# A change to a kernel

A Trainium2 kernel in raw Bass. Each change is traced through the code before it is run; then its result is given, and at the end why.

## The inputs

From the reference program:

~~~python
kernel_name = 'mk_xattn_ffn_d2_seqx_r8_992da3'
~~~

The reference program's inputs, by name, type and shape:

~~~text
x: float32 [128, 64, 128]
ctx_1024: float32 [128, 64, 128]
itok_BxS2_0_2047: int32 [128, 64]
mask_SxS2_bk1: bool [64, 64]
mask_BxS2_bf0: bool [128, 64]
L0_xattn_Wq: float32 [128, 128]
L0_xattn_bq: float32 [128]
L0_xattn_Wk: float32 [128, 128]
L0_xattn_bk: float32 [128]
L0_xattn_Wv: float32 [128, 128]
L0_xattn_bv: float32 [128]
L0_xattn_Wo: float32 [128, 128]
L0_xattn_bo: float32 [128]
L0_ffn_Wg: float32 [128, 8]
L0_ffn_W1: float32 [8, 128, 512]
L0_ffn_W2: float32 [8, 512, 128]
L1_xattn_Wq: float32 [128, 128]
L1_xattn_bq: float32 [128]
L1_xattn_Wk: float32 [128, 128]
L1_xattn_bk: float32 [128]
L1_xattn_Wv: float32 [128, 128]
L1_xattn_bv: float32 [128]
L1_xattn_Wo: float32 [128, 128]
L1_xattn_bo: float32 [128]
L1_ffn_W_fc: float32 [512, 128]
L1_ffn_W_proj: float32 [128, 512]
~~~

## The kernel

This version passes the check below. Parts that the changes do not touch are left out, as marked.

~~~python
from contextlib import ExitStack
import concourse.bass as bass
from concourse import mybir
ALU = mybir.AluOpType
ACT = mybir.ActivationFunctionType
AX = mybir.AxisListType
F32 = mybir.dt.float32
BF16 = mybir.dt.bfloat16
U8 = mybir.dt.uint8
U32 = mybir.dt.uint32
P = 128
BATCH, SEQ, DIM = 128, 64, 128
HEADS, HEAD = 16, 8
TOKENS = BATCH * SEQ
TILES = 4
CHUNK = TILES * P
CHUNKS = TOKENS // CHUNK
# ... lines 18 to 21 left out
EXPERTS, FF = 8, 512
FC = FF // P
SCALE = HEAD ** -0.5
EPS = 1e-5
MASKED = -3.0e38
TOP = 2
ROWS = 256
HALF_ROWS = ROWS // P
BLOCKS = (TOP * TOKENS + EXPERTS * (ROWS - 1)) // ROWS
REGION = TOKENS
# ... lines 32 to 37 stand in the diff
    with ctx:
        def sb(name, shape, dt=F32):
            return ctx.enter_context(nc.sbuf_tensor(name, shape, dt))
        def sem(name):
            return ctx.enter_context(nc.semaphore(name))
        bank = [ctx.enter_context(nc.psum_tensor(f"bank{i}", [P, 512], F32)) for i in range(8)]
        x = sb("x", [P, CHUNKS * TILES, DIM])
        ident = sb("ident", [P, P])
        identb = sb("identb", [P, P], BF16)
        head_mask = sb("head_mask", [P, HH])
        lower = sb("lower", [P, EXPERTS, EXPERTS])
        before = sb("before", [P, P])
        beforeb = sb("beforeb", [P, P], BF16)
        onesb = sb("onesb", [P, P], BF16)
        region = sb("region", [P, EXPERTS])
# ... lines 53 to 60 left out
        w_gate = sb("w_gate", [P, EXPERTS])
        w12 = sb("w12", [P, 2, EXPERTS, FF])
        w_fc = sb("w_fc", [P, FF])
        w_proj = sb("w_proj", [P, FC, DIM])
# ... lines 65 to 77 stand in the diff
        xT = sb("xT", [P, CHUNK])
        ctx_in = [sb(f"ctx_in{i}", [P, TILES, DIM]) for i in range(2)]
# ... lines 80 to 87 left out
        probsT = [sb(f"probsT{i}", [P, 4, P]) for i in range(2)]
# ... lines 89 to 94 stand in the diff
        rank = sb("rank", [P, TILES, EXPERTS])
        chosen = sb("chosen", [P, TOP, TILES, EXPERTS])
        selected = sb("selected", [P, TILES, EXPERTS], BF16)
        seen = sb("seen", [P, EXPERTS], BF16)
# ... lines 99 to 104 stand in the diff
        gexp = sb("gexp", [P, TILES, EXPERTS])
        top_exp = sb("top_exp", [P, TOP, TILES])
        row = sb("row", [P, TOP, TILES])
        to_row = sb("to_row", [P, TOP, TILES], U32)
        rows_to = sb("rows_to", [P, TOP, TILES], U32)
        row_of = sb("row_of", [P, CHUNKS, TOP * TILES])
# ... lines 111 to 113 left out
        weight_of = sb("weight_of", [P, CHUNKS, TOP * TILES])
        counts = sb("counts", [P, EXPERTS])
# ... lines 116 to 123 left out
        block_info = sb("block_info", [P, 3])
        block_row = sb("block_row", [1, P], U32)
        block_expert = sb("block_expert", [1, P], U32)
# ... lines 127 to 129 left out
        zeros = sb("zeros", [P, DIM])
# ... lines 131 to 146 left out
        by_expert = nc.dram_tensor("by_expert", (SCRATCH, DIM), F32).ap()
        results = nc.dram_tensor("results", (BLOCKS * ROWS, DIM), F32).ap()
        s_first = sem("s_first")
        s_const = sem("s_const")
        s_x = [sem(f"s_x{i}") for i in range(2)]
        s_out = [sem(f"s_out{i}") for i in range(2)]
        s_setup = sem("s_setup")
# ... lines 154 to 157 left out
        A = [dict() for _ in range(2)]
        for l in range(2):
            for name in ("ctx_in0", "ctx_in1", "ctx_turned", "x_turned", "k_made", "q_made", "v_made", "scores",
                         "turned", "pv", "o_turned", "wo", "ctx_evac", "x_evac", "k_evac", "k_ready", "q_ready",
# ... lines 162 to 168 stand in the diff
        F = {n: sem(f"sf_{n}") for n in ("stats", "rstd", "xhat", "spikes", "count",  "x_turned", "x_evac", "hidden", "relu", "square", "y", "y_evac",
                                         "out")}
        block = ctx.enter_context(nc.Block())
        def tiles_of(t, c):
            return [t[:, bass.ds(c * TILES + j, 1), :].rearrange("p a d -> p (a d)") for j in range(TILES)]
# ... lines 174 to 180 stand in the diff
                sp.dma_start(dst, src, **how).then_inc(landed[0], 16)
            landed = [s_first]
            const(ident[:, :], d["ident"])
            const(head_mask[:, :], d["head_mask"])
            sp.dma_start(ctx_in[0][:, :, :], ctx_d[:, 0:TILES, :]).then_inc(A[0]["ctx_in0"], 16)
            sp.dma_start(x[:, 0:TILES, :], x_d[:, 0:TILES, :]).then_inc(s_x[0], 16)
# ... lines 187 to 216 left out
            with sp.Fori(0, CHUNKS // 2 - 1) as i:
                for p in range(2):
                    c = 2 * i + p
                    sp.wait_ge(s_x[p], 16 * (i + 1))
                    sp.dma_start(chunk_of(x, c + 2), chunk_of(x_d, c + 2)).then_inc(s_x[p], 16)
# ... lines 222 to 232 stand in the diff
                if turned is not None:
                    sp.wait_ge(E["turned"], turned)
# ... lines 235 to 257 left out
            for p in range(2):
                sp.wait_ge(s_out[p], 16 * (CHUNKS // 2))
        @block.vector
        def _(dve):
            dve.memset(q_masked[:, :, :, :], 0.0)
            for p in range(2):
# ... lines 264 to 270 stand in the diff
                    dve.memset(v_ext[p][64 * h2:64 * h2 + 64, :, :, h2 * (HEAD + 1) + HEAD], 1.0)
            dve.wait_ge(s_first, N_FIRST)
            dve.tensor_copy(identb[:, :], ident[:, :]).then_inc(s_setup, 1)
            def make_masks():
                dve.wait_ge(s_const, N_CONST)
# ... lines 276 to 283 left out
            def add_expert(c, slot, p, i):
                if slot == 0:
                    dve.wait_ge(E[f"gathered{p}"], 16 * TOP * TILES * (i + 1))
                for j, t in enumerate(tiles_of(x, c)):
                    k = slot * TILES + j
                    w = weight_of[:, bass.ds(c, 1), k:k + 1].rearrange("p a b -> p (a b)")
                    last = dve.scalar_tensor_tensor(out=t, in0=y_in[p][:, k, :], scalar=w, in1=t,
# ... lines 291 to 303 stand in the diff
                    dve.wait_ge(s["scores"], HALVES * c + u + 1)
# ... lines 305 to 310 left out
                def shift(u):
# ... lines 312 to 335 left out
                def residual(c, p):
                    dve.wait_ge(s["wo"], c + 1)
# ... lines 338 to 345 stand in the diff
                            invert_sums(c - 1, 3)
                        if u == 4:
                            invert_sums(c, 0)
                        if u == 6:
                            invert_sums(c, 1)
                        dve.drain()
                        mask_top(u)
                        shift(u)
                        if before is not None:
                            normalise()
                        if u == 2 and not first:
                            residual(c - 1, 1 - p)
                        if u == 0 and not last:
                            if l == 0:
                                dve.wait_ge(s_x[1 - p], 16 * i)
# ... lines 361 to 368 stand in the diff
                            mask_k(c + 1, 1 - p, (range(4, 6), range(6, 7), range(7, 8))[u - 3])
# ... lines 370 to 375 stand in the diff
                    dve.wait_ge(s_x[0], 16)
                take_stats(0)
# ... lines 378 to 482 stand in the diff
                              .broadcast_to([P, EXPERTS, n]), each(counts, n), ALU.is_lt)
            dve.tensor_tensor(tail[:, :, :], tail_rows[:, :, :], halves(counts), ALU.add)
# ... lines 485 to 496 left out
            dve.tensor_tensor(tail_to[:, :, :], tail[:, :, :], unused[:, :, :], ALU.add).then_inc(R["tails"], 1)
# ... lines 498 to 519 left out
            dve.tensor_scalar(block_info[:, 1:2], block_info[:, 1:2], 1.0 / REGION, None, ALU.mult)
            dve.drain()
# ... lines 522 to 529 stand in the diff
            for e in reversed(range(1, EXPERTS)):
                dve.tensor_scalar(moved_by[:, :, :], row_of[:, :, :], float(e * REGION), moved[:, e - 1:e],
# ... lines 532 to 535 left out
            dve.tensor_copy(result_row[:, :, :], row_of[:, :, :]).then_inc(R["result_rows"], 1)
# ... lines 537 to 622 left out
            finish(CHUNKS - 1, 1, CHUNKS // 2 - 1)
# ... lines 624 to 656 stand in the diff
                    gather(0, 0, True)
                    gather(1, 1, True)
# ... lines 659 to 685 stand in the diff
                    pool.indirect_dma_start(by_expert[:, :], bass.IndirectOffsetOnAxis(
                        ap=tail_to[:, k, e:e + 1], axis=0), zeros[:, :], None).then_inc(R["zeroed"], 16)
            def gather(c, p, first):
                if not first:
                    pool.wait_ge(E["added"], c - 1)
                rows = result_row[:, bass.ds(c, 1), :].rearrange("p a k -> p (a k)")
# ... lines 692 to 703 left out
# ... lines 704 to 715 stand in the diff
                s = A[l]
                def take_ctx(c):
                    act.wait_ge(s["ctx_turned"], c + 1)
                    copy(ctxT[:, :], bank[5][:, :]).then_inc(s["ctx_evac"], 1)
# ... lines 720 to 735 left out
                def take_x(c):
                    act.wait_ge(s["x_turned"], c + 1)
                    copy(xT[:, :], bank[5][:, :]).then_inc(s["x_evac"], 1)
# ... lines 739 to 759 left out
# ... lines 760 to 772 stand in the diff
                        norm(c + 1, s)
                    exponent(c, 3)
                    take_o(c, 0, 5)
                    if not last:
                        mask_k(c + 1, 1 - p, range(0, 2))
                    exponent(c, 4)
                    if not last:
                        take_x(c + 1)
                        mask_k(c + 1, 1 - p, range(2, 3))
                    exponent(c, 5)
                    if not last:
                        take_v(c + 1, 1 - p)
                    take_o(c, 1, 5)
                    if not last:
                        mask_k(c + 1, 1 - p, range(3, 4))
                    exponent(c, 6)
                    if not last:
# ... lines 790 to 795 stand in the diff
                mask_k(0, 0, range(HH // 2))
# ... lines 797 to 807 stand in the diff
                act.wait_ge(s["x_turned"], c + 1)
                copy(xT[:, :], bank[4][:, :]).then_inc(s["x_evac"], 1)
# ... lines 810 to 828 stand in the diff
# ... lines 829 to 892 left out
        def _(pe):
            pe.wait_ge(s_first, N_FIRST)
            pe.wait_ge(s_setup, 1)
            def turn(dst, src, done):
# ... lines 897 to 902 stand in the diff
# ... lines 903 to 961 left out
                def turn_o(c, j, b):
                    pe.wait_ge(s["o_norm"], TILES * c + j + 1)
                    pe.transpose(bank[b][:, 0:P], o_norm[:, :], ident[:, :]).then_inc(s["o_turned"], 1)
                def project_o(c, j, first=False):
                    if j == 0 and not first:
                        pe.wait_ge(s["residual"], c)
                    pe.wait_ge(s["o_evac"], TILES * c + j + 1)
# ... lines 969 to 975 stand in the diff
                            scores(c, p, u + 2)
                        if u == 0 and not first:
                            turn_o(c - 1, 3, 6)
                        if u == 1:
# ... lines 980 to 995 stand in the diff
                            weigh(c, p, 3)
                        if u == 5:
                            if not last:
                                make_v(c + 1)
                                pe.wait_ge(s["x_evac"], c + 2)
                            turn_o(c, 1, 5)
                            weigh(c, p, 4)
                        if u == 6:
                            project_o(c, 1)
                            if not last:
                                make_q(c + 1)
                            weigh(c, p, 5)
                        if u == 7:
                            if not last:
                                scores(c + 1, 1 - p, 0)
                                pe.wait_ge(s["v_ready"], c + 2)
                            turn_o(c, 2, 6)
                            weigh(c, p, 6)
                            if not last:
                                scores(c + 1, 1 - p, 1)
                            project_o(c, 2)
                            weigh(c, p, 7)
                pe.matmul(bank[7][:, 0:DIM], b_v[l][:, :].broadcast_to([P, P]), wo, start=True, stop=True)\
                  .then_inc(s["bias"], 1)
# ... lines 1020 to 1023 left out
# ... lines 1024 to 1070 stand in the diff
                pe.wait_ge(E[f"in{p}"], 16 * (i + 1))
# ... lines 1072 to 1190 left out
        "region": np.tile(np.arange(EXPERTS, dtype=np.float32) * REGION, (P, 1)),
# ... lines 1192 to 1205 left out
~~~

## The check

Each version is built for the chip and then run in the instruction-level simulator with its race detector on. The run must end, and the outputs must be finite and agree with the reference within bounds. A version can fail by a data race, a semaphore race, a deadlock, NaN or inf, wrong values, a read of memory that it has not written, or a refusal by the build. The simulator fills memory that was never written with NaN and refuses most reads of bytes that still belong to an earlier tile.

## Change 1, to the kernel above

~~~diff
--- before.py
+++ after.py
@@ -32,6 +32,8 @@
 SPARE = EXPERTS * REGION
 UNUSED = SPARE + ROWS
 SCRATCH = UNUSED + EXPERTS * ROWS
+RING = 4
+LOOPS = (CHUNKS - 4) // RING
 STEPS, BETA, THRESHOLD = 5, 0.9, 1.0
 def program(nc, d):
     ctx = ExitStack()
@@ -65,13 +67,13 @@
         pad_words = sb("pad_words", [P, CHUNKS * TILES, SEQ // 4], U32)
         attn_words = sb("attn_words", [P, SEQ // 4], U32)
         mask_add = sb("mask_add", [P, CHUNKS * TILES, SEQ], BF16)
-        stats = sb("stats", [P, TILES, 6])
-        meanvar = sb("meanvar", [P, TILES, 2])
+        stats = [sb(f"stats{i}", [P, TILES, 6]) for i in range(2)]
+        meanvar = [sb(f"meanvar{i}", [P, TILES, 2]) for i in range(2)]
         var = sb("var", [P, TILES])
         eps = sb("eps", [P, TILES])
-        shift = sb("shift", [P, TILES])
+        shift = [sb(f"shift{i}", [P, TILES]) for i in range(2)]
         power = sb("power", [P, TILES])
-        rstd = sb("rstd", [P, TILES])
+        rstd = [sb(f"rstd{i}", [P, TILES]) for i in range(2)]
         square = sb("square", [P, TILES])
         x_bias = [sb(f"x_bias{i}", [P, TILES, DIM]) for i in range(2)]
         xhat = sb("xhat", [P, TILES, DIM])
@@ -89,6 +91,8 @@
         rsum = sb("rsum", [P, HEADS])
         o_norm = sb("o_norm", [P, DIM])
         oT = sb("oT", [P, P])
+        routed = [sb(f"routed{i}", [P, TILES, DIM]) for i in range(RING)]
+        routedT = sb("routedT", [P, CHUNK])
         logits = sb("logits", [P, TILES, EXPERTS])
         above = sb("above", [P, TILES, EXPERTS, EXPERTS])
         equal = sb("equal", [P, TILES, EXPERTS, EXPERTS])
@@ -99,6 +103,7 @@
         tile_sum = sb("tile_sum", [P, EXPERTS])
         place = sb("place", [P, TILES, EXPERTS])
         picked = sb("picked", [P, TOP, TILES, EXPERTS])
+        picked_exp = sb("picked_exp", [P, TOP, TILES, EXPERTS])
         top = sb("top", [P, TILES])
         gsum = sb("gsum", [P, TILES])
         ssum = sb("ssum", [P, TILES])
@@ -162,7 +167,7 @@
                          "exp", "o_evac", "stats", "rstd", "xhat", "x_bias", "sub", "o_norm", "v_ready", "residual", "bias"):
                 A[l][name] = sem(f"s{l}_{name}")
         R = {n: sem(f"sr_{n}") for n in ("stats", "rstd", "xhat", "x_turned", "x_evac", "gate", "dist", "gexp",
-                                         "selected", "place", "rows", "scattered", "seen", "counts",
+                                         "logits", "selected", "place", "placed", "rows", "rows_taken", "scattered", "seen", "counts",
                                          "tails", "zeroed", "info", "turned_info", "table", "result_rows")}
         E = {n: sem(f"se_{n}") for n in ("in0", "in1", "turned", "evac", "w1", "w2", "hidden", "relu", "y", "out",
                                          "stored0", "stored1", "gathered0", "gathered1", "added")}
@@ -174,7 +179,7 @@
         def chunk_of(t, c):
             return t[:, bass.ds(c * TILES, TILES), :]
         N_FIRST = 16 * (2 + 4 + 4 + 1 + 1)
-        N_CONST = 16 * (4 + 4 + 1 + 1 + 4 + 12 + 1)
+        N_CONST = 16 * (4 + 4 + 1 + 1 + 4 + 12)
         @block.sync
         def _(sp):
             def const(dst, src, **how):
@@ -222,11 +227,11 @@
                     sp.wait_ge(A[0]["ctx_turned"], c + 1)
                     sp.dma_start(ctx_in[p][:, :, :], chunk_of(ctx_d, c + 2)).then_inc(A[0][f"ctx_in{p}"], 16)
             sp.wait_ge(s_setup, 1)
-            const(by_expert[SPARE:SPARE + ROWS, :].rearrange("(n p) d -> p n d", p=P),
-                  zeros[:, :].rearrange("p (a d) -> p a d", a=1).broadcast_to([P, HALF_ROWS, DIM]))
-            sp.wait_ge(s_const, N_CONST)
+            sp.dma_start(by_expert[SPARE:SPARE + ROWS, :].rearrange("(n p) d -> p n d", p=P),
+                  zeros[:, :].rearrange("p (a d) -> p a d", a=1).broadcast_to([P, HALF_ROWS, DIM]))\
+              .then_inc(R["zeroed"], 16)
             sp.wait_ge(R["scattered"], 16 * TOP * TILES * CHUNKS)
-            sp.wait_ge(R["zeroed"], 16 * HALF_ROWS * EXPERTS)
+            sp.wait_ge(R["zeroed"], 16 * (HALF_ROWS * EXPERTS + 1))
             sp.wait_ge(R["table"], 1)
             rows = [sp.alloc_register(f"load_row{i}") for i in range(2)]
             def load_block(p, r, turned):
@@ -264,7 +269,7 @@
                 dve.memset(v_ext[p][:, :, :, :], 0.0)
             dve.memset(zeros[:, :], 0.0)
             dve.memset(onesb[:, :], 1.0)
-            dve.memset(seen[:, :], 0.0)
+            dve.memset(seen[:, :], 0.0).then_inc(R["seen"], 1)
             dve.drain()
             for p in range(2):
                 for h2 in range(2):
@@ -291,13 +296,71 @@
                                                     op0=ALU.mult, op1=ALU.add)
                 if slot == TOP - 1:
                     last.then_inc(E["added"], 1)
-            def take_stats(c):
+            def take_stats(c, n=0):
                 for j, t in enumerate(tiles_of(x, c)):
-                    dve.bn_stats(stats[:, j, :], t)
-            def mean_var(done):
+                    dve.bn_stats(stats[n][:, j, :], t)
+            def mean_var(done, n=0):
                 for j in range(TILES):
-                    last = dve.bn_aggr(meanvar[:, j, :], stats[:, j, :])
+                    last = dve.bn_aggr(meanvar[n][:, j, :], stats[n][:, j, :])
                 last.then_inc(done, 1)
+            full = [P, TILES, EXPERTS, EXPERTS]
+            top_full = [P, TOP, TILES, EXPERTS]
+            def split(t):
+                return t.rearrange("p (a j) e -> p a j e", a=1).broadcast_to(top_full)
+            def choose(c):
+                dve.wait_ge(R["gate"], c + 1)
+                dve.tensor_copy(logits[:, :, :], bank[7][:, 0:TILES * EXPERTS].rearrange("p (j e) -> p j e", j=TILES))\
+                   .then_inc(R["logits"], 1)
+                yield
+                dve.tensor_reduce(top[:, :], logits[:, :, :], AX.X, ALU.max)
+                other = logits[:, :, :].rearrange("p j (a e) -> p j a e", a=1).broadcast_to(full)
+                own = logits[:, :, :].rearrange("p j (e a) -> p j e a", a=1).broadcast_to(full)
+                low = lower[:, :, :].rearrange("p (a e) f -> p a e f", a=1).broadcast_to(full)
+                dve.tensor_tensor(above[:, :, :, :], other, own, ALU.is_gt)
+                dve.tensor_tensor(equal[:, :, :, :], other, own, ALU.is_equal)
+                yield
+                t = top[:, :].rearrange("p (j a) -> p j a", a=1).broadcast_to([P, TILES, EXPERTS])
+                dve.tensor_tensor(gexp[:, :, :], logits[:, :, :], t, ALU.subtract).then_inc(R["dist"], 1)
+                dve.tensor_tensor(equal[:, :, :, :], equal[:, :, :, :], low, ALU.mult)
+                yield
+                dve.tensor_tensor(above[:, :, :, :], above[:, :, :, :], equal[:, :, :, :], ALU.add)
+                yield
+                dve.tensor_reduce(rank[:, :, :], above[:, :, :, :], AX.X, ALU.add)
+                yield
+                dve.tensor_scalar(selected[:, :, :], rank[:, :, :], TOP - 0.5, None, ALU.is_lt)\
+                   .then_inc(R["selected"], 1)
+                for k in range(TOP):
+                    dve.tensor_scalar(chosen[:, k, :, :], rank[:, :, :], float(k), None, ALU.is_equal)
+                yield
+            def find_rows(c):
+                first_row = region[:, :].rearrange("p (a e) -> p a e", a=1).broadcast_to([P, TILES, EXPERTS])
+                dve.wait_ge(R["place"], c + 1)
+                dve.tensor_tensor(place[:, :, :], bank[5][:, 0:TILES * EXPERTS].rearrange("p (j e) -> p j e", j=TILES),
+                                  first_row, ALU.add).then_inc(R["placed"], 1)
+                dve.tensor_reduce(tile_sum[:, :], selected[:, :, :].rearrange("p j e -> p e j"), AX.X, ALU.add)
+                dve.wait_ge(R["gexp"], c + 1)
+                dve.tensor_reduce(gsum[:, :], gexp[:, :, :], AX.X, ALU.add)
+                dve.tensor_tensor(picked_exp[:, :, :, :], chosen[:, :, :, :], split(gexp[:, :, :]), ALU.mult)
+                yield
+                dve.tensor_tensor(seen[:, :], seen[:, :], tile_sum[:, :], ALU.add).then_inc(R["seen"], 1)
+                dve.tensor_tensor(picked[:, :, :, :], chosen[:, :, :, :], split(place[:, :, :]), ALU.mult)
+                dve.tensor_reduce(top_exp[:, :, :], picked_exp[:, :, :, :], AX.X, ALU.add)
+                yield
+                dve.tensor_reduce(row[:, :, :], picked[:, :, :, :], AX.X, ALU.add)
+                dve.scalar_tensor_tensor(out=ssum[:, :], in0=gsum[:, :], scalar=1e-9, in1=top_exp[:, 0, :],
+                                         op0=ALU.mult, op1=ALU.add)
+                yield
+                dve.wait_ge(R["rows_taken"], c + 1)
+                dve.tensor_copy(to_row[:, :, :], row[:, :, :]).then_inc(R["rows"], 1)
+                dve.tensor_copy(row_of[:, bass.ds(c, 1), :], row[:, :, :].rearrange("p (a k) j -> p a (k j)", a=1))
+                dve.tensor_tensor(ssum[:, :], ssum[:, :], top_exp[:, 1, :], ALU.add)
+                yield
+                dve.reciprocal(ssum[:, :], ssum[:, :])
+                yield
+                r = ssum[:, :].rearrange("p (a j) -> p a j", a=1).broadcast_to([P, TOP, TILES])
+                w = weight_of[:, bass.ds(c, 1), :].rearrange("p a (k j) -> p (a k) j", k=TOP)
+                dve.tensor_tensor(w, top_exp[:, :, :], r, ALU.mult)
+                yield
             def attention(l):
                 s = A[l]
                 def top_score(c, u):
@@ -338,8 +401,12 @@
                     dve.wait_ge(s["x_bias"], c + 1)
                     dve.tensor_tensor(chunk_of(x, c), bank[7][:, :].rearrange("p (j d) -> p j d", j=TILES),
                                       x_bias[p][:, :, :], ALU.add).then_inc(s["residual"], 1)
-                def chunk(c, i, p, first, last, ahead):
+                def chunk(c, i, p, first, last, ahead, back):
                     top_score(c, 0)
+                    if l == 0 and back >= 3:
+                        finding = find_rows(c - 3)
+                    if l == 0 and back >= 2:
+                        choosing = choose(c - 2)
                     for u in range(HALVES):
                         before = (u - 4) // 2 if u in (4, 6) else 3 if u == 0 and not first else None
                         if u == 0 and not first:
@@ -361,8 +428,16 @@
                             take_stats(c + 1)
                         if u == 1 and not last:
                             mean_var(s["stats"])
+                        if l == 0 and back >= 3 and u < 6:
+                            next(finding)
+                        if l == 0 and back >= 1 and u == 3:
+                            take_stats(c - 1, 1)
+                        if l == 0 and back >= 1 and u == 4:
+                            mean_var(R["stats"], 1)
                         if u + 1 < HALVES:
                             top_score(c, u + 1)
+                        if l == 0 and back >= 2 and u >= 3 and u < 7:
+                            next(choosing)
                         if l == 1 and u in (5, 6) and ahead is not None:
                             add_expert(c + 2, u - 5, p, ahead)
                         if u in (3, 4, 5) and not last:
@@ -370,6 +445,10 @@
                     invert_sums(c, 2)
                     dve.drain()
                     normalise()
+                    if l == 0 and back >= 2:
+                        next(choosing)
+                        dve.drain()
+                        next(choosing)
                 dve.wait_ge(s["bias"], 1)
                 dve.tensor_tensor(b_o[l][:, :], b_o[l][:, :], bank[7][:, 0:DIM], ALU.add).then_inc(s["bias"], 1)
                 if l == 0:
@@ -378,105 +457,46 @@
                 dve.drain()
                 mean_var(s["stats"])
                 mask_k(0, 0, range(HH // 2, HH))
-                chunk(0, 1, 0, True, False, 1)
-                with dve.Fori(0, CHUNKS // 2 - 2) as i:
-                    for p in range(2):
-                        chunk(2 * i + 1 + p, i + 2, 1 - p, False, False, i + 1 + p)
-                chunk(CHUNKS - 3, CHUNKS // 2, 1, False, False, CHUNKS // 2 - 1)
-                chunk(CHUNKS - 2, CHUNKS // 2, 0, False, False, None)
-                chunk(CHUNKS - 1, 0, 1, False, True, None)
+                if l == 0:
+                    for c in range(3):
+                        if c == 2:
+                            dve.wait_ge(s_const, N_CONST)
+                            dve.tensor_copy(beforeb[:, :], before[:, :]).then_inc(s_setup, 1)
+                        chunk(c, (c + 1) // 2 + 1, c % 2, c == 0, False, None, c)
+                    with dve.Fori(0, LOOPS) as i:
+                        for q in range(RING):
+                            chunk(RING * i + 3 + q, 2 * i + 3 + q // 2, (3 + q) % 2, False, False, None, 3)
+                    chunk(CHUNKS - 1, 0, 1, False, True, None, 3)
+                else:
+                    chunk(0, 1, 0, True, False, 1, 0)
+                    with dve.Fori(0, CHUNKS // 2 - 2) as i:
+                        for p in range(2):
+                            chunk(2 * i + 1 + p, i + 2, 1 - p, False, False, i + 1 + p, 0)
+                    chunk(CHUNKS - 3, CHUNKS // 2, 1, False, False, CHUNKS // 2 - 1, 0)
+                    chunk(CHUNKS - 2, CHUNKS // 2, 0, False, False, None, 0)
+                    chunk(CHUNKS - 1, 0, 1, False, True, None, 0)
                 invert_sums(CHUNKS - 1, 3)
                 dve.drain()
                 normalise()
                 residual(CHUNKS - 1, 1)
                 dve.drain()
             attention(0)
-            full = [P, TILES, EXPERTS, EXPERTS]
-            top_full = [P, TOP, TILES, EXPERTS]
-            def split(t):
-                return t.rearrange("p (a j) e -> p a j e", a=1).broadcast_to(top_full)
-            def choose(c):
-                dve.wait_ge(R["gate"], c + 1)
-                dve.tensor_copy(logits[:, :, :], bank[5][:, 0:TILES * EXPERTS].rearrange("p (j e) -> p j e", j=TILES))
-                dve.drain()
-                dve.tensor_reduce(top[:, :], logits[:, :, :], AX.X, ALU.max)
-                other = logits[:, :, :].rearrange("p j (a e) -> p j a e", a=1).broadcast_to(full)
-                own = logits[:, :, :].rearrange("p j (e a) -> p j e a", a=1).broadcast_to(full)
-                low = lower[:, :, :].rearrange("p (a e) f -> p a e f", a=1).broadcast_to(full)
-                dve.tensor_tensor(above[:, :, :, :], other, own, ALU.is_gt)
-                dve.tensor_tensor(equal[:, :, :, :], other, own, ALU.is_equal)
-                dve.drain()
-                t = top[:, :].rearrange("p (j a) -> p j a", a=1).broadcast_to([P, TILES, EXPERTS])
-                dve.tensor_tensor(gexp[:, :, :], logits[:, :, :], t, ALU.subtract).then_inc(R["dist"], 1)
-                dve.tensor_tensor(equal[:, :, :, :], equal[:, :, :, :], low, ALU.mult)
-                dve.drain()
-                dve.tensor_tensor(above[:, :, :, :], above[:, :, :, :], equal[:, :, :, :], ALU.add)
-                dve.drain()
-                dve.tensor_reduce(rank[:, :, :], above[:, :, :, :], AX.X, ALU.add)
-                dve.drain()
-                dve.tensor_scalar(selected[:, :, :], rank[:, :, :], TOP - 0.5, None, ALU.is_lt)\
-                   .then_inc(R["selected"], 1)
-                for k in range(TOP):
-                    dve.tensor_scalar(chosen[:, k, :, :], rank[:, :, :], float(k), None, ALU.is_equal)
-            def weights(c):
-                dve.drain()
-                dve.wait_ge(R["gexp"], c + 1)
-                dve.tensor_reduce(gsum[:, :], gexp[:, :, :], AX.X, ALU.add)
-                dve.tensor_tensor(picked[:, :, :, :], chosen[:, :, :, :], split(gexp[:, :, :]), ALU.mult)
-                dve.drain()
-                dve.tensor_reduce(top_exp[:, :, :], picked[:, :, :, :], AX.X, ALU.add)
-                dve.drain()
-                dve.scalar_tensor_tensor(out=ssum[:, :], in0=gsum[:, :], scalar=1e-9, in1=top_exp[:, 0, :],
-                                         op0=ALU.mult, op1=ALU.add)
-                dve.drain()
-                dve.tensor_tensor(ssum[:, :], ssum[:, :], top_exp[:, 1, :], ALU.add)
-                dve.drain()
-                dve.reciprocal(ssum[:, :], ssum[:, :])
-                dve.drain()
-                r = ssum[:, :].rearrange("p (a j) -> p a j", a=1).broadcast_to([P, TOP, TILES])
-                w = weight_of[:, bass.ds(c, 1), :].rearrange("p a (k j) -> p (a k) j", k=TOP)
-                dve.tensor_tensor(w, top_exp[:, :, :], r, ALU.mult)
-            def find_rows(c):
-                dve.wait_ge(R["place"], c + 1)
-                dve.tensor_reduce(tile_sum[:, :], selected[:, :, :].rearrange("p j e -> p e j"), AX.X, ALU.add)
-                first_row = region[:, :].rearrange("p (a e) -> p a e", a=1).broadcast_to([P, TILES, EXPERTS])
-                dve.tensor_tensor(place[:, :, :], bank[6][:, 0:TILES * EXPERTS].rearrange("p (j e) -> p j e", j=TILES),
-                                  first_row, ALU.add)
-                dve.drain()
-                dve.tensor_tensor(seen[:, :], seen[:, :], tile_sum[:, :], ALU.add).then_inc(R["seen"], 1)
-                dve.tensor_tensor(picked[:, :, :, :], chosen[:, :, :, :], split(place[:, :, :]), ALU.mult)
-                dve.drain()
-                dve.tensor_reduce(row[:, :, :], picked[:, :, :, :], AX.X, ALU.add)
-                dve.drain()
-            def put_rows(c):
-                dve.tensor_copy(to_row[:, :, :], row[:, :, :]).then_inc(R["rows"], 1)
-                dve.tensor_copy(row_of[:, bass.ds(c, 1), :], row[:, :, :].rearrange("p (a k) j -> p a (k j)", a=1))
-            def route(c, last, first=False):
-                choose(c)
-                if not last:
-                    take_stats(c + 1)
+            dve.drain()
+            take_stats(CHUNKS - 1, 1)
+            dve.drain()
+            mean_var(R["stats"], 1)
+            for c in range(CHUNKS - 3, CHUNKS):
+                for step in find_rows(c):
                     dve.drain()
-                    mean_var(R["stats"])
-                weights(c)
-                find_rows(c)
-                if not first:
-                    dve.wait_ge(R["scattered"], 16 * TOP * TILES * c)
-                put_rows(c)
-            dve.wait_ge(s_const, N_CONST)
-            take_stats(0)
-            dve.tensor_copy(beforeb[:, :], before[:, :]).then_inc(s_setup, 1)
-            dve.drain()
-            mean_var(R["stats"])
-            route(0, False, True)
-            with dve.Fori(1, CHUNKS - 1) as c:
-                route(c, False)
-            route(CHUNKS - 1, True)
+                if c < CHUNKS - 1:
+                    for step in choose(c + 1):
+                        dve.drain()
             def each(t, n):
                 return t[:, :].rearrange("p (e a) -> p e a", a=1).broadcast_to([P, EXPERTS, n])
             def halves(t):
                 return t[:, :].rearrange("p (a e) -> p a e", a=1).broadcast_to([P, HALF_ROWS, EXPERTS])
             dve.wait_ge(R["counts"], 1)
-            dve.tensor_copy(counts[:, :], bank[6][:, 0:EXPERTS])
+            dve.tensor_copy(counts[:, :], bank[5][:, 0:EXPERTS])
             dve.drain()
             n = REGION // ROWS
             dve.tensor_tensor(started[:, :, :], starts[:, :].rearrange("p (a n) -> p a n", a=1)
@@ -522,8 +542,8 @@
             dve.tensor_tensor(block_info[:, 0:1], block_info[:, 0:1], block_info[:, 2:3], ALU.add)\
                .then_inc(R["info"], 1)
             dve.wait_ge(R["turned_info"], 1)
-            dve.tensor_copy(block_row[:, :], bank[6][0:1, 0:P]).then_inc(R["table"], 1)
-            dve.tensor_copy(block_expert[:, :], bank[6][0:1, P:2 * P]).then_inc(R["table"], 1)
+            dve.tensor_copy(block_row[:, :], bank[5][0:1, 0:P]).then_inc(R["table"], 1)
+            dve.tensor_copy(block_expert[:, :], bank[5][0:1, P:2 * P]).then_inc(R["table"], 1)
             dve.drain()
             dve.tensor_scalar(moved[:, :], nblocks[:, :], -float(ROWS), float(REGION), ALU.mult, ALU.add)
             dve.drain()
@@ -624,33 +644,48 @@
         @block.gpsimd
         def _(pool):
             pool.memset(power[:, :], -0.5)
-            pool.memset(eps[:, :], EPS)
+            pool.memset(eps[:, :], EPS).then_inc(R["rows_taken"], 1)
             pool.drain()
-            def layer_norm(c, s):
+            def layer_norm(c, s, n=0):
                 pool.wait_ge(s["stats"], c + 1)
-                pool.tensor_tensor(var[:, :], meanvar[:, :, 1], eps[:, :], ALU.add)
+                pool.tensor_tensor(var[:, :], meanvar[n][:, :, 1], eps[:, :], ALU.add)
                 pool.drain()
-                pool.tensor_tensor(rstd[:, :], var[:, :], power[:, :], ALU.pow)
+                pool.tensor_tensor(rstd[n][:, :], var[:, :], power[:, :], ALU.pow)
                 pool.drain()
-                pool.tensor_tensor(square[:, :], rstd[:, :], rstd[:, :], ALU.mult)
+                pool.tensor_tensor(square[:, :], rstd[n][:, :], rstd[n][:, :], ALU.mult)
                 pool.drain()
                 pool.tensor_tensor(square[:, :], square[:, :], var[:, :], ALU.mult)
                 pool.drain()
                 pool.tensor_scalar(square[:, :], square[:, :], -0.5, 1.5, ALU.mult, ALU.add)
                 pool.drain()
-                pool.tensor_tensor(rstd[:, :], rstd[:, :], square[:, :], ALU.mult)
+                pool.tensor_tensor(rstd[n][:, :], rstd[n][:, :], square[:, :], ALU.mult)
                 pool.drain()
-                pool.tensor_tensor(square[:, :], meanvar[:, :, 0], rstd[:, :], ALU.mult)
+                pool.tensor_tensor(square[:, :], meanvar[n][:, :, 0], rstd[n][:, :], ALU.mult)
                 pool.drain()
-                pool.tensor_scalar(shift[:, :], square[:, :], -1.0, None, ALU.mult).then_inc(s["rstd"], 1)
+                pool.tensor_scalar(shift[n][:, :], square[:, :], -1.0, None, ALU.mult).then_inc(s["rstd"], 1)
+            def scatter(c, q):
+                pool.wait_ge(R["rows"], c + 1)
+                pool.tensor_tensor(rows_to[:, :, :], to_row[:, :, :],
+                                   zeros[:, 0:TOP * TILES].bitcast(U32).rearrange("p (k j) -> p k j", k=TOP), ALU.add)\
+                    .then_inc(R["rows_taken"], 1)
+                pool.drain()
+                for k in range(TOP):
+                    for j in range(TILES):
+                        pool.indirect_dma_start(by_expert[:, :], bass.IndirectOffsetOnAxis(
+                            ap=rows_to[:, k, j:j + 1], axis=0), routed[q][:, j, :], None).then_inc(R["scattered"], 16)
+                pool.wait_ge(R["scattered"], 16 * TOP * TILES * (c + 1))
             def attention(l):
                 s = A[l]
-                def chunk(c, p, first, ahead):
+                def chunk(c, p, first, ahead, q=None):
                     layer_norm(c, s)
                     if not first:
                         pool.wait_ge(s["residual"], c - 1)
                     bo = b_o[l][:, :].rearrange("p (a d) -> p a d", a=1).broadcast_to([P, TILES, DIM])
                     pool.tensor_tensor(x_bias[p][:, :, :], chunk_of(x, c), bo, ALU.add).then_inc(s["x_bias"], 1)
+                    if l == 0 and q is None and c >= 2 or q is not None:
+                        layer_norm(c - 2, R, 1)
+                    if q is not None:
+                        scatter(c - RING, q)
                     if l == 1 and ahead:
                         gather(c + 2, p, False)
                 if l == 1:
@@ -659,27 +694,24 @@
                 pool.wait_ge(s["bias"], 2)
                 for p in range(2):
                     chunk(p, p, True, True)
+                if l == 0:
+                    for c in range(2, RING):
+                        chunk(c, c % 2, False, False)
+                    with pool.Fori(1, CHUNKS // RING) as i:
+                        for q in range(RING):
+                            chunk(RING * i + q, q % 2, False, False, q)
+                    return
                 with pool.Fori(1, CHUNKS // 2 - 1) as i:
                     for p in range(2):
                         chunk(2 * i + p, p, False, True)
                 for p in range(2):
                     chunk(CHUNKS - 2 + p, p, False, False)
             attention(0)
-            pool.wait_ge(s_const, N_CONST)
-            def scatter(c):
-                pool.wait_ge(R["rows"], c + 1)
-                pool.tensor_tensor(rows_to[:, :, :], to_row[:, :, :],
-                                   zeros[:, 0:TOP * TILES].bitcast(U32).rearrange("p (k j) -> p k j", k=TOP), ALU.add)
-                pool.drain()
-                for k in range(TOP):
-                    for j in range(TILES):
-                        pool.indirect_dma_start(by_expert[:, :], bass.IndirectOffsetOnAxis(
-                            ap=rows_to[:, k, j:j + 1], axis=0), xhat[:, j, :], None).then_inc(R["scattered"], 16)
-            layer_norm(0, R)
-            with pool.Fori(0, CHUNKS - 1) as c:
-                layer_norm(c + 1, R)
-                scatter(c)
-            scatter(CHUNKS - 1)
+            layer_norm(CHUNKS - 2, R, 1)
+            scatter(CHUNKS - 4, (CHUNKS - 4) % RING)
+            layer_norm(CHUNKS - 1, R, 1)
+            for c in range(CHUNKS - 3, CHUNKS):
+                scatter(c, c % RING)
             pool.wait_ge(R["tails"], 1)
             for k in range(HALF_ROWS):
                 for e in range(EXPERTS):
@@ -704,12 +736,22 @@
         def _(act):
             def copy(dst, src):
                 return act.activation(dst, src, ACT.Copy)
-            def norm(c, s):
-                act.wait_ge(s["rstd"], c + 1)
-                for j, t in enumerate(tiles_of(x, c)):
-                    last = act.activation(xhat[:, j, :], t, ACT.Identity, scale=rstd[:, j:j + 1],
-                                          bias=shift[:, j:j + 1])
-                last.then_inc(s["xhat"], 1)
+            def norm(c, s, n=0, dst=None, tiles=range(TILES)):
+                if tiles[0] == 0:
+                    act.wait_ge(s_first, N_FIRST)
+                    act.wait_ge(s["rstd"], c + 1)
+                t = tiles_of(x, c)
+                for j in tiles:
+                    last = act.activation((xhat if dst is None else dst)[:, j, :], t[j], ACT.Identity,
+                                          scale=rstd[n][:, j:j + 1], bias=shift[n][:, j:j + 1])
+                if tiles[-1] == TILES - 1:
+                    last.then_inc(s["xhat"], 1)
+            def take_routed(c):
+                act.wait_ge(R["x_turned"], c + 1)
+                copy(routedT[:, :], bank[6][:, :]).then_inc(R["x_evac"], 1)
+            def gate_exp(c):
+                act.wait_ge(R["dist"], c + 1)
+                act.activation(gexp[:, :, :], gexp[:, :, :], ACT.Exp).then_inc(R["gexp"], 1)
             act.wait_ge(s_first, N_FIRST)
             act.wait_ge(s_setup, 1)
             def attention(l):
@@ -760,13 +802,17 @@
                 def take_o(c, j, b):
                     act.wait_ge(s["o_turned"], TILES * c + j + 1)
                     copy(oT[:, :], bank[b][:, 0:P]).then_inc(s["o_evac"], 1)
-                def chunk(c, p, first, last):
+                def chunk(c, p, first, last, back=0, q=None):
                     exponent(c, 0)
                     if not first:
                         take_o(c - 1, 3, 6)
+                    if back >= 2:
+                        norm(c - 2, R, 1, routed[(q - 2) % RING], range(2, TILES))
                     exponent(c, 1)
                     if not last:
                         take_ctx(c + 1)
+                    if back >= 2:
+                        take_routed(c - 2)
                     exponent(c, 2)
                     if not last:
                         take_k(c + 1)
@@ -790,6 +836,10 @@
                         take_q(c + 1)
                     exponent(c, 7)
                     take_o(c, 2, 6)
+                    if back >= 2:
+                        gate_exp(c - 2)
+                    if back >= 1:
+                        norm(c - 1, R, 1, routed[(q - 1) % RING], range(0, 2))
                 norm(0, s)
                 take_ctx(0)
                 take_k(0)
@@ -797,11 +847,19 @@
                 take_x(0)
                 take_q(0)
                 take_v(0, 0)
-                chunk(0, 0, True, False)
-                with act.Fori(0, CHUNKS // 2 - 1) as i:
-                    for p in range(2):
-                        chunk(2 * i + 1 + p, 1 - p, False, False)
-                chunk(CHUNKS - 1, 1, False, True)
+                if l == 0:
+                    for c in range(3):
+                        chunk(c, c % 2, c == 0, False, c, c % RING)
+                    with act.Fori(0, LOOPS) as i:
+                        for q in range(RING):
+                            chunk(RING * i + 3 + q, (3 + q) % 2, False, False, 3, (3 + q) % RING)
+                    chunk(CHUNKS - 1, 1, False, True, 3, (CHUNKS - 1) % RING)
+                else:
+                    chunk(0, 0, True, False)
+                    with act.Fori(0, CHUNKS // 2 - 1) as i:
+                        for p in range(2):
+                            chunk(2 * i + 1 + p, 1 - p, False, False)
+                    chunk(CHUNKS - 1, 1, False, True)
                 take_o(CHUNKS - 1, 3, 6)
             attention(0)
             def take_x(c, s):
@@ -810,19 +868,12 @@
             def relu(dst, n, s, slot):
                 act.wait_ge(s["hidden"], n + 1)
                 act.activation(dst, bank[slot][:, :], ACT.Relu).then_inc(s["relu"], 1)
-            def route(c, last):
-                act.wait_ge(R["dist"], c + 1)
-                act.activation(gexp[:, :, :], gexp[:, :, :], ACT.Exp).then_inc(R["gexp"], 1)
-                if not last:
-                    act.wait_ge(R["scattered"], 16 * TOP * TILES * (c + 1))
-                    norm(c + 1, R)
-                    take_x(c + 1, R)
-            act.wait_ge(s_const, N_CONST)
-            norm(0, R)
-            take_x(0, R)
-            with act.Fori(0, CHUNKS - 1) as c:
-                route(c, False)
-            route(CHUNKS - 1, True)
+            norm(CHUNKS - 2, R, 1, routed[(CHUNKS - 2) % RING], range(2, TILES))
+            take_routed(CHUNKS - 2)
+            norm(CHUNKS - 1, R, 1, routed[(CHUNKS - 1) % RING])
+            gate_exp(CHUNKS - 2)
+            take_routed(CHUNKS - 1)
+            gate_exp(CHUNKS - 1)
             def take_hidden(b, p, first):
                 if not first:
                     act.wait_ge(E["y"], b - 1)
@@ -897,6 +948,27 @@
                 for j in range(TILES):
                     last = pe.transpose(dst[:, j * P:(j + 1) * P], src[:, j, :], ident[:, :])
                 last.then_inc(done, 1)
+            def turn_routed(c, q, x_chunks):
+                pe.wait_ge(R["xhat"], c + 1)
+                pe.wait_ge(A[0]["o_evac"], TILES * x_chunks)
+                turn(bank[6], routed[q], R["x_turned"])
+            def gate(c, chunks):
+                pe.wait_ge(A[0]["residual"], chunks)
+                pe.wait_ge(R["x_evac"], c + 1)
+                for j in range(TILES):
+                    last = pe.matmul(bank[7][:, j * EXPERTS:(j + 1) * EXPERTS], routedT[:, j * P:(j + 1) * P],
+                                     w_gate[:, :], start=True, stop=True)
+                last.then_inc(R["gate"], 1)
+            def count_before(c):
+                pe.wait_ge(R["seen"], c + 1)
+                pe.wait_ge(R["selected"], c + 1)
+                out = bank[5][:, 0:TILES * EXPERTS].rearrange("p (j e) -> p j e", j=TILES)
+                pe.matmul(out, beforeb[:, :], selected[:, :, :], start=True, stop=False)
+                for j in range(TILES - 1):
+                    pe.matmul(out[:, j + 1:TILES, :], onesb[:, :],
+                              selected[:, j:j + 1, :].broadcast_to([P, TILES - 1 - j, EXPERTS]), start=False, stop=False)
+                pe.matmul(out, onesb[:, :], seen[:, :].rearrange("p (a e) -> p a e", a=1)
+                          .broadcast_to([P, TILES, EXPERTS]), start=False, stop=True).then_inc(R["place"], 1)
             def attention(l):
                 s = A[l]
                 wq, wk, wv, wo = (w_attn[l][:, i, :] for i in range(4))
@@ -969,7 +1041,10 @@
                     ins = pe.matmul(bank[7][:, j * P:(j + 1) * P], oT[:, :], wo, start=True, stop=True)
                     if j == TILES - 1:
                         ins.then_inc(s["wo"], 1)
-                def chunk(c, i, p, first, last):
+                def chunk(c, i, p, first, last, back=0, q=None):
+                    if back >= 3:
+                        pe.wait_ge(s["q_ready"], c + 1)
+                        count_before(c - 3)
                     for u in range(HALVES):
                         turn_scores(c, u)
                         if u < HALVES - 2:
@@ -980,16 +1055,26 @@
                             weigh(c, p, 0)
                             if not first:
                                 project_o(c - 1, 3)
+                            if back >= 3:
+                                pe.wait_ge(R["placed"], c - 2)
                             if not last:
                                 turn_ctx(c + 1, i, 1 - p)
+                            if back >= 2:
+                                turn_routed(c - 2, (q - 2) % RING, c)
                         if u == 2:
+                            if back >= 2:
+                                pe.wait_ge(R["x_evac"], c - 1)
                             if not last:
                                 make_k(c + 1)
                             weigh(c, p, 1)
                         if u == 3:
+                            if back >= 2:
+                                gate(c - 2, c)
                             turn_o(c, 0, 5)
                             weigh(c, p, 2)
                         if u == 4:
+                            if back >= 2:
+                                pe.wait_ge(R["logits"], c - 1)
                             project_o(c, 0, first)
                             if not last:
                                 turn_x(c + 1)
@@ -1024,47 +1109,36 @@
                 make_v(0)
                 scores(0, 0, 0)
                 scores(0, 0, 1)
-                chunk(0, 0, 0, True, False)
-                with pe.Fori(0, CHUNKS // 2 - 1) as i:
-                    for p in range(2):
-                        chunk(2 * i + 1 + p, i + 1, 1 - p, False, False)
-                chunk(CHUNKS - 1, 0, 1, False, True)
+                if l == 0:
+                    for c in range(3):
+                        if c == 2:
+                            pe.wait_ge(s_const, N_CONST)
+                            pe.wait_ge(s_setup, 2)
+                        chunk(c, (c + 1) // 2, c % 2, c == 0, False, c, c % RING)
+                    with pe.Fori(0, LOOPS) as i:
+                        for q in range(RING):
+                            chunk(RING * i + 3 + q, 2 * i + 2 + q // 2, (3 + q) % 2, False, False, 3, (3 + q) % RING)
+                    chunk(CHUNKS - 1, 0, 1, False, True, 3, (CHUNKS - 1) % RING)
+                else:
+                    chunk(0, 0, 0, True, False)
+                    with pe.Fori(0, CHUNKS // 2 - 1) as i:
+                        for p in range(2):
+                            chunk(2 * i + 1 + p, i + 1, 1 - p, False, False)
+                    chunk(CHUNKS - 1, 0, 1, False, True)
                 turn_o(CHUNKS - 1, 3, 6)
                 project_o(CHUNKS - 1, 3)
             attention(0)
-            def gate(c):
-                pe.wait_ge(R["x_evac"], c + 1)
-                for j in range(TILES):
-                    last = pe.matmul(bank[5][:, j * EXPERTS:(j + 1) * EXPERTS], xT[:, j * P:(j + 1) * P],
-                                     w_gate[:, :], start=True, stop=True)
-                last.then_inc(R["gate"], 1)
-            def count_before(c, first):
-                if not first:
-                    pe.wait_ge(R["seen"], c)
-                pe.wait_ge(R["selected"], c + 1)
-                out = bank[6][:, 0:TILES * EXPERTS].rearrange("p (j e) -> p j e", j=TILES)
-                pe.matmul(out, beforeb[:, :], selected[:, :, :], start=True, stop=False)
-                for j in range(TILES - 1):
-                    pe.matmul(out[:, j + 1:TILES, :], onesb[:, :],
-                              selected[:, j:j + 1, :].broadcast_to([P, TILES - 1 - j, EXPERTS]), start=False, stop=False)
-                pe.matmul(out, onesb[:, :], seen[:, :].rearrange("p (a e) -> p a e", a=1)
-                          .broadcast_to([P, TILES, EXPERTS]), start=False, stop=True).then_inc(R["place"], 1)
-            pe.wait_ge(s_const, N_CONST)
-            pe.wait_ge(s_setup, 2)
-            pe.wait_ge(R["xhat"], 1)
-            turn(bank[4], xhat, R["x_turned"])
-            gate(0)
-            count_before(0, True)
-            with pe.Fori(1, CHUNKS) as c:
-                pe.wait_ge(R["xhat"], c + 1)
-                turn(bank[4], xhat, R["x_turned"])
-                gate(c)
-                count_before(c, False)
-            pe.wait_ge(R["seen"], CHUNKS)
-            pe.matmul(bank[6][:, 0:EXPERTS], onesb[:, :], seen[:, :], start=True, stop=True).then_inc(R["counts"], 1)
+            count_before(CHUNKS - 3)
+            for c in range(CHUNKS - 2, CHUNKS):
+                turn_routed(c, c % RING, CHUNKS)
+                gate(c, CHUNKS)
+                count_before(c)
+            pe.wait_ge(R["seen"], CHUNKS + 1)
+            pe.wait_ge(R["placed"], CHUNKS)
+            pe.matmul(bank[5][:, 0:EXPERTS], onesb[:, :], seen[:, :], start=True, stop=True).then_inc(R["counts"], 1)
             pe.wait_ge(R["info"], 1)
             for k in range(2):
-                last = pe.transpose(bank[6][0:1, k * P:(k + 1) * P], block_info[:, k:k + 1], ident[:, :])
+                last = pe.transpose(bank[5][0:1, k * P:(k + 1) * P], block_info[:, k:k + 1], ident[:, :])
             last.then_inc(R["turned_info"], 1)
             pe.wait_ge(R["table"], 2)
             def turn_block(b, p, i, first):
~~~

### Trace

1. Diff, hunk by hunk.
- Constants: `RING = 4`, `LOOPS = (16-4)//4 = 3`.
- Buffers: `stats`, `meanvar`, `shift`, `rstd` become pairs. `routed[0..3]`, `routedT`, `picked_exp` are new. `x_bias` is unchanged.
- Semaphores: R gains `logits`, `placed`, `rows_taken`. `N_CONST` loses one load.
- SP: the SPARE zeroing now increments `R["zeroed"]`, and the wait becomes 16*(16+1).
- DVE: the `seen` memset increments `seen`. Routing becomes the generators `choose` (logits from bank 7) and `find_rows` (place from bank 5), interleaved into layer 0. An epilogue covers chunks 13 to 15. Counts and table move to bank 5.
- Pool: `layer_norm(c-2, R, 1)` and `scatter(c-4, q)` go inside chunks, with an epilogue.
- ACT: `norm` is split into tiles 0-1 and 2-3; `take_routed` and `gate_exp` sit inside chunks, with an epilogue.
- PE: `turn_routed` (bank 6), `gate` (bank 7) and `count_before` (bank 5) go inside chunks, with an epilogue.

2. Trip counts. CHUNKS = 16. DVE, ACT and PE run chunks 0, 1, 2, then `4*i+3+q` for i = 0..2 (3 to 14), then 15. Pool runs 0 to 3, then `Fori(1, 4)` (4 to 15). Pool normalises R chunks 0..13 inside, then 14 and 15. It scatters 0..11 inside, then 12 to 15. All sixteen chunks are covered once.

3. Constants. Does a use precede its load? `w_gate`, `lower` and `before` are first used in chunk 2, `region` in chunk 3. DVE and PE both wait `s_const, N_CONST` before chunk 2, and PE waits `s_setup, 2` for `beforeb`. The load removed from the count is the one that stood after the context loop, so the wait no longer depends on `ctx_turned` of late chunks. Which engine issues the remaining loads, and where, is partly left out; the printed order raises no cycle.

4. `zeroed`. Two producers share it, but the printed wait asks for all 17 increments of 16, so no subset meets it. The SPARE write may overlap scatters in time. Its rows start at `EXPERTS * REGION`, above ordinary scatter rows, so the bytes differ.

5. DVE generators. `find_rows` has six yields, with `next` at u = 0..5. `choose` has six yields: u = 3..6, then two at the end. Each half executes `dve.drain()` before the next step, and a drain separates the final two. For c = 3, find_rows(0) reads `selected`, `chosen` and `gexp`. choose(1) rewrites `gexp` at u = 5 and `selected` at the end, after those reads. This closes.

6. `seen` count. PE in chunk c waits `seen >= c-2`. The memset gives 1 and find_rows(0..c-4) give c-3, so the sum is c-2. At the end it is 17 = CHUNKS+1. DVE rewrites `seen` only after waiting `place`, hence after the matmul that read it.

7. `rows_taken`. The memset gives 1. find_rows(0) waits 1, and find_rows(c) waits c+1, given by scatter(c-1). For c = 5 in DVE chunk 8, scatter(4) is in Pool chunk 8, which needs rows 5 from DVE chunk 7 and R stats 7 from chunk 7, u = 4. No cycle. `rows_to` is rewritten only after the full `scattered` wait, matching the Trainium skill's DMA rule that only the full increment means the data has landed.

8. `routed` ring. ACT writes chunk c's tiles after `rstd >= c+1`, which Pool gives in chunk c+2. Scatter(c-4) finished, with its wait, in Pool chunk c. Slots agree: q = c % 4. This closes.

9. PSUM. Bank 5: `count_before(c-3)` precedes `turn_ctx(c+1)`, which is held by `placed >= c-2`. Bank 6: `turn_routed` waits `o_evac >= 4*c`, and the next writer waits `x_evac >= c-1`. Bank 7: `gate` waits `residual >= c`, and `project_o(c, 0)` waits `logits >= c-1`. The evacuation inside the left-out `make_q` and `take_q` is not printed; the wait on `q_ready` stands in front of `count_before(c-3)`. No fault appears in the printed lines.

10. `meanvar[1]`, steady state. Can DVE overwrite it while Pool reads? For chunk c, DVE writes in its chunk c+1, u = 4. Pool's read for c-1 ends before its `rstd` increment. ACT waits that in `norm(c - 1, R, 1, ..., range(0, 2))` at the end of chunk c, before the exponents of c+1. At u = 4 DVE runs `invert_sums(c, 0)`; its wait is left out, but sums of tile 0 need `weigh` output and so ACT exponents. Closed on that basis.

11. `rstd[1]` and `shift[1]`, steady state. Can Pool overwrite them while ACT reads tiles 2-3? For chunk c-1 ACT reads them in chunk c+1, before `exponent(c+1, 1)`. Pool rewrites for chunk c after R stats c+1, made by DVE at u = 4 of chunk c+1, after tile 0's sums. Those sums depend on exponents 0 and 1, so ACT's read comes first in its strict FIFO. The protection comes from the exponent following the read.

12. The same pair at the tail, where no exponent follows. ACT runs `chunk(15, ...)`, ending with `norm(14, ..., range(0, 2))`. Next comes `take_o(CHUNKS - 1, 3, 6)`, which increments `o_evac` to 64. Only then comes `norm(CHUNKS - 2, R, 1, routed[...], range(2, TILES))`, reading `rstd[1]` and `shift[1]` for chunk 14.

Pool runs `layer_norm(CHUNKS - 2, R, 1)`, `scatter(12, 0)`, then `layer_norm(CHUNKS - 1, R, 1)`, which waits only `R["stats"] >= 16` and then writes `rstd[n]`.

13. Does R stats 16 depend on that late ACT read? It is incremented by DVE's `mean_var(R["stats"], 1)` after `take_stats(CHUNKS - 1, 1)`, after `residual(CHUNKS - 1, 1)`, which waits `wo >= 16`. PE's `project_o(15, 3)` gives that after `o_evac >= 64`. The increment to 64 belongs to `take_o`, issued before the reads of tiles 2-3. DVE's epilogue waits on `place`, `gexp` and `gate` come after `mean_var`. So the chain ends one instruction group too early on ACT.

14. Could another Pool wait close it? `scatter(12)` waits rows 13, from DVE chunk 15, and its own DMAs. `rstd` 15 is Pool's own signal and orders Pool before ACT, the wrong direction. The late read is announced by `R["xhat"]` 15, which PE's `turn_routed(14)` waits, and no Pool wait before the write descends from it. The write of `rstd[1]` and `shift[1]` for chunk 15 and ACT's read for chunk 14 are therefore unordered. Simulated times may lie far apart, yet nothing orders them.

15. Is `meanvar[1]` at the tail hit too? DVE writes it after `wo` 16, hence after `take_o(15, 3)`. That follows ACT's `norm(14, range(0, 2))`, which waited `rstd >= 15`, so Pool's read is done. This one closes.

16. Remaining tail. PE's gate(15) writes bank 7 after `count_before(14)` waited `selected >= 15`, past the logits copy. find_rows(13) needs scatter(12), find_rows(14) scatter(13) and find_rows(15) scatter(14), all reachable. The final counts wait `placed` 16. No deadlock.

17. Weighing. Values and progress look right throughout, and the loops are ordered. The one gap is Pool's `layer_norm(15, R, 1)` rewriting `rstd[1]` and `shift[1]` against ACT's `norm(14, ..., range(2, TILES))`. It is present on every schedule as a missing edge, though a detector that looks only at overlap in time could miss it. The forecast is a data race.

Verdict before the run: it fails with a data race (chance of passing: 17 in 100).

### Result

The version failed with a data race.

~~~text
RaceCondition: Single-core race (core 0)
WRITE(rstd1) without proper synchronization with prior op READ(rstd1) which is Activation instruction #567, but this WRITE is only synchronized with Activation instructions through #566.
Prior Instruction I-4686 : ACT Activation out=[dt.float32@routed2_set+256:[[512, 128], [1, 128]]] in=[dt.float32@x_set+7424:[[8192, 128], [1, 128]], dt.float32@shift1_set+2:[[4, 128], [1, 1]], dt.float32@rstd1_set+2:[[4, 128], [1, 1]], 0] func=ActivationFunctionType.Identity 
Current Instruction I-3417 :  PL TensorTensor out=[dt.float32@rstd1_set:[[4, 128], [1, 4]]] in=[dt.float32@var_set:[[4, 128], [1, 4]], dt.float32@power_set:[[4, 128], [1, 4]]] op=AluOpType.pow 
~~~

## Trying a fix

Steps 12 to 14 found this fault. The offsets `routed2_set+256` and `x_set+7424` name tile 2 of chunk 14, Activation #567. The Pool `pow` of `layer_norm(CHUNKS - 1, R, 1)` is ordered only through #566, so it needs a wait on `R["xhat"]` reaching 15.

~~~diff
--- before.py
+++ after.py
@@ -710,4 +710,5 @@
             layer_norm(CHUNKS - 2, R, 1)
             scatter(CHUNKS - 4, (CHUNKS - 4) % RING)
+            pool.wait_ge(R["xhat"], CHUNKS - 1)
             layer_norm(CHUNKS - 1, R, 1)
             for c in range(CHUNKS - 3, CHUNKS):
~~~

The fifteenth increment of `R["xhat"]` sits on tile 3 of chunk 14, so both late reads of `rstd[1]` and `shift[1]` finish before Pool rewrites them. The sixteenth needs `rstd` 16, made after this wait, so the count is not racy. ACT reaches chunk 14's tiles without needing this Pool norm, so no cycle forms. What remains is a second fault hidden by the first, in the expert phase or in left-out lines about banks and scratch rows. Chance of passing: 82 in 100.

The patched version stopped with an error in the simulator.

~~~text
RuntimeError: Attempt to update semaphore #181 sr_zeroed in software dma but it must start at 0 and instead its value is 16
~~~

### A second try, on top of the first

The `rstd1` race is gone and a second fault that it hid now shows. Change 1 made the SP zeroing of `SPARE` increment `R["zeroed"]` by 16. After `R["tails"]`, Pool issues `indirect_dma_start` from `zeros`, also incrementing `R["zeroed"]`. The simulator demands that a semaphore used by a software DMA start at 0, and finds 16, exactly the SP increment. Step 4 checked only the total of 17 increments. The repair here gives the SP write its own semaphore, with both totals still awaited before blocks load; counting it in `N_CONST` on `s_const` again would bring back the late wait that the change removed. Pool's old `s_const` wait also ordered the `SPARE` write before the tail zeroing, and in case its rows can pass the end of the last region, Pool takes the new wait there as well.

~~~diff
--- before.py
+++ after.py
@@ -169,5 +169,5 @@
         R = {n: sem(f"sr_{n}") for n in ("stats", "rstd", "xhat", "x_turned", "x_evac", "gate", "dist", "gexp",
                                          "logits", "selected", "place", "placed", "rows", "rows_taken", "scattered", "seen", "counts",
-                                         "tails", "zeroed", "info", "turned_info", "table", "result_rows")}
+                                         "tails", "zeroed", "spare", "info", "turned_info", "table", "result_rows")}
         E = {n: sem(f"se_{n}") for n in ("in0", "in1", "turned", "evac", "w1", "w2", "hidden", "relu", "y", "out",
                                          "stored0", "stored1", "gathered0", "gathered1", "added")}
@@ -230,7 +230,8 @@
             sp.dma_start(by_expert[SPARE:SPARE + ROWS, :].rearrange("(n p) d -> p n d", p=P),
                   zeros[:, :].rearrange("p (a d) -> p a d", a=1).broadcast_to([P, HALF_ROWS, DIM]))\
-              .then_inc(R["zeroed"], 16)
+              .then_inc(R["spare"], 16)
             sp.wait_ge(R["scattered"], 16 * TOP * TILES * CHUNKS)
-            sp.wait_ge(R["zeroed"], 16 * (HALF_ROWS * EXPERTS + 1))
+            sp.wait_ge(R["zeroed"], 16 * HALF_ROWS * EXPERTS)
+            sp.wait_ge(R["spare"], 16)
             sp.wait_ge(R["table"], 1)
             rows = [sp.alloc_register(f"load_row{i}") for i in range(2)]
@@ -715,4 +716,5 @@
                 scatter(c, c % RING)
             pool.wait_ge(R["tails"], 1)
+            pool.wait_ge(R["spare"], 16)
             for k in range(HALF_ROWS):
                 for e in range(EXPERTS):
~~~

`R["zeroed"]` now receives only Pool's sixteen software DMAs and starts at 0, so its total is again 256, as before the change. `R["spare"]` receives one DMA of 16, issued before SP waits for `scattered`, so Pool's new wait closes no cycle. One more semaphore is allocated; number 181 in the message leaves room below 256, most likely. Later phases have not yet run past this point, so a fault in the table, gathers or layer 1 could still show. Chance of passing: 85 in 100.

The patched version passed the check.

The passing run confirms that the waits on `R["xhat"]` and the separate `R["spare"]` remove both faults under the check; it was not run on a chip. This cures both. It gives up overlap of Pool's norm for chunk 15 with ACT's late tiles. That tail rows "can pass the end of the last region" was not shown; it rests on left-out lines. "Step 4 checked only the total" is false: it also compared the `SPARE` rows with the ordinary scatter rows.

## Why change 1 failed

The rule for the race comes from the Trainium skill's architecture page: engines run in parallel, and only semaphores order their accesses. In the passing kernel, `mean_var(R["stats"])` followed `choose(c)`. Its `gate` wait descended from `x_evac`, and so from ACT's norm of chunk c. A chip lacks the edge too and could normalise chunk 14 with chunk 15's statistics; whether its timing would expose this was not run.

The second fault follows the rule in the Trainium skill's DMA page: a DMA's semaphore is dedicated and must be 0 at its first DMA use. The simulator's message applies it to the DMAs that Pool issues in software. Before the change the `SPARE` write went through `const` and counted on `s_const`, so `R["zeroed"]` belonged to Pool's tail DMAs alone. A total that no subset of increments can meet does not excuse a mixed semaphore. What a chip would do with the mixed count was not run.

The trace in hindsight. The forecast was right, by the true cause; steps 12 to 14 decided it and hold. Step 4 was right about the total of 272 but did not ask who increments `R["zeroed"]` first: in the second run SP's write had raised it to 16 before Pool's first software DMA on it, which the simulator refused. It also did not compare the `SPARE` rows with the rows of Pool's tail zeroing, which lost its order after the `SPARE` write when Pool's `s_const` wait went. Step 17 is false where it calls the race "The one gap": the mixed semaphore was a second fault. Steps 9, 10 and 11 rest partly on left-out lines: the evacuation in `make_q` and `take_q`, and the waits inside `invert_sums`. The patched version passed with no added wait inside the Pool chunks, so under the check the steady state of step 11 is ordered as it says. Step 17's doubt that a detector might miss the pair is settled: it was reported.

To carry over. When a loop body is interleaved into another pipeline, take each reused buffer at the tail and find a wait that descends from the last read, or from an instruction that cannot complete before that read has. In the steady state a later instruction on the reader's queue may supply the order that the epilogue lacks. When a DMA moves to another semaphore, check which kinds of DMA already use it and its value at their first use, besides the total.
